# A change to a kernel

A Trainium2 kernel in Tile for eight cores. Each change is traced through the code before it is run; then its result is given, and at the end why.

## The inputs

From the reference program:

~~~python
kernel_name = 'mk_adj_ffn_d2_adj_r2_4f2064'
~~~

The reference program's inputs, by name, type and shape, before any split over the cores:

~~~text
x: bfloat16 [2048, 512]
adj: bfloat16 [2048, 2048]
L0_gnn_W_seq: bfloat16 [512, 512]
L0_gnn_a1: bfloat16 [32]
L0_gnn_a2: bfloat16 [32]
L0_gnn_W_out: bfloat16 [512, 512]
L0_gnn_b_out: bfloat16 [512]
L0_ffn_gate_w: bfloat16 [512, 8]
L0_ffn_w_gate: bfloat16 [8, 512, 384]
L0_ffn_w_up: bfloat16 [8, 512, 384]
L0_ffn_w_down: bfloat16 [8, 384, 512]
L1_ffn_Wr: bfloat16 [512, 8]
L1_ffn_br: bfloat16 [8]
L1_ffn_W1: bfloat16 [8, 512, 2048]
L1_ffn_b1: bfloat16 [8, 2048]
L1_ffn_W2: bfloat16 [8, 2048, 512]
L1_ffn_b2: bfloat16 [8, 512]
~~~

## The kernel

This version passes the check below. Parts that the changes do not touch are left out, as marked.

~~~python
from contextlib import ExitStack
import numpy as np
import ml_dtypes
import concourse.bass as bass
import concourse.tile as tile
from concourse import mybir
F32 = mybir.dt.float32
BF16 = mybir.dt.bfloat16
FP16 = mybir.dt.float16
I32 = mybir.dt.int32
U32 = mybir.dt.uint32
AF = mybir.ActivationFunctionType
OP = mybir.AluOpType
AX = mybir.AxisListType
# ... lines 15 to 17 left out
N, D, H, DH = 2048, 512, 16, 32
E, I0, HID, CAP = 8, 384, 2048, 512
# ... lines 20 to 30 left out
def _consts():
# ... lines 32 to 53 left out
    ix = np.zeros((128, 16, 3))
# ... lines 55 to 60 left out
    off, arrs, at = {}, [], 0
# ... lines 62 to 65 left out
    return np.concatenate(arrs, axis=1).astype(ml_dtypes.bfloat16), off
def kernel(tc, ins, outs, dbg=None):
# ... lines 68 to 80 left out
        tc.sbuf_pool(name="cst", bufs=1) as cst,
        tc.sbuf_pool(name="res", bufs=1) as res,
        tc.sbuf_pool(name="sm", bufs=2) as sm,
        tc.sbuf_pool(name="w0", bufs=1) as w0,
# ... lines 85 to 87 left out
    ):
# ... lines 89 to 95 left out
        def C(k):
            o, n = coff[k]
            return cp[:, o : o + n]
        ident = C("ident")
        wseq = w0.tile([128, 4, D], BF16, name="wseq")
        nc.sync.dma_start(out=wseq[:], in_=ins["L0_gnn_W_seq"][:, :].rearrange("(k p) n -> p k n", p=128))
        adjR = w0.tile([128, 2, N], BF16, name="adjR")
# ... lines 103 to 105 left out
        adjC = w0.tile([128, 16, 256], BF16, name="adjC")
        gw = cst.tile([128, 4, E], BF16, name="gw")
        wr = cst.tile([128, 4, E], BF16, name="wr")
        br = cst.tile([128, E], BF16, name="br")
        wg, wu, wd = [], [], []
        wm = moe_w.enter_context(tc.sbuf_pool(name="wm", bufs=1, side="right"))
        for e in range(E):
            wg.append(wm.tile([128, 4, I0], BF16, name=f"wg{e}"))
            wu.append(wm.tile([128, 4, I0], BF16, name=f"wu{e}"))
            wd.append(wm.tile([128, 3, D], BF16, name=f"wd{e}"))
        b1r = cst.tile([16, 128], BF16, name="b1r")
        b2b = cst.tile([128, D], BF16, name="b2b")
        ohe = cst.tile([128, E], F32, name="ohe")
        zero = cst.tile([128, 1024], BF16, name="zero")
# ... lines 120 to 149 left out
        onef = cst.tile([1, 1], F32, name="onef")
        nc.gpsimd.memset(onef[:], 1.0)
        mhalf = cst.tile([128, 2], F32, name="mhalf")
# ... lines 153 to 158 left out
        iotaS = cst.tile([128, 128], FP16, name="iotaS")
# ... lines 160 to 163 left out
        def send(cc, i, dst, src, **pattern):
            inc = cc.remote_dma_broadcast_einops(dst, src, remote_sem=cc.sems[i], **pattern)
            cc.wait_inc(cc.sems[i], inc, acquire=[dst])
        AG = "R p f -> S p R f"
        class Norm:
            def __init__(self, chunks):
                self.chunks = chunks
                self.st = sm.tile([128, 2, chunks, 6], F32, name=f"ln_st{chunks}")
                self.mv = sm.tile([128, 2, 2], F32, name="ln_mv")
                self.rs = sm.tile([128, 2], F32, name="ln_rs")
            def stats(self, a, c, src):
                nc.vector.bn_stats(out=self.st[:, a, c, :], in_=src)
            def finish(self, a, deg=None):
                nc.vector.bn_aggr(out=self.mv[:, a, :], in_=self.st[:, a, :, :].rearrange("p c s -> p (c s)"))
                ve = sm.tile([128, 1], F32, name="ln_ve", bufs=4)
                if deg is None:
                    nc.vector.tensor_scalar(out=ve[:], in0=self.mv[:, a, 1:2], scalar1=EPS, scalar2=None, op0=OP.add)
                else:
                    nc.vector.tensor_scalar(out=ve[:], in0=self.mv[:, a, 1:2], scalar1=EPS, scalar2=deg, op0=OP.add, op1=OP.mult)
                nc.gpsimd.tensor_tensor(out=self.rs[:, a : a + 1], in0=ve[:], in1=mhalf[:, 0:1], op=OP.pow)
            def apply(self, a, src, dst):
                nc.vector.tensor_scalar(
                    out=dst, in0=src, scalar1=self.mv[:, a, 0:1], scalar2=self.rs[:, a : a + 1], op0=OP.subtract, op1=OP.mult,
                )
        def transpose_rows(src, dst, a, psp, on_act, tpb=2):
            pt = psp.tile([128, 4, 128], BF16, name="tp", bufs=tpb)
# ... lines 190 to 195 left out
        def top2(lg, sel, wt, after_sel=None):
            v8 = sm.tile([128, 2, 8], F32, name="t2_v")
            ix = sm.tile([128, 2, 8], U32, name="t2_i")
            ixf = sm.tile([128, 2, 2], F32, name="t2_f")
            d = sm.tile([128, 2, 1], F32, name="t2_d")
            g = sm.tile([128, 2, 2], F32, name="t2_g")
            oh = sm.tile([128, 2, 2, 8], F32, name="t2_o")
            for a in range(2):
                nc.vector.max(out=v8[:, a, :], in_=lg[:, a, :])
            for a in range(2):
                nc.vector.max_index(out=ix[:, a, :], in_max=v8[:, a, :], in_values=lg[:, a, :])
            nc.vector.tensor_tensor(out=d[:], in0=v8[:, :, 1:2], in1=v8[:, :, 0:1], op=OP.subtract)
            nc.gpsimd.tensor_tensor(out=g[:, :, 1:2], in0=ebase[:].rearrange("p (a o) -> p a o", o=1), in1=d[:], op=OP.pow)
            nc.vector.tensor_copy(out=ixf[:], in_=ix[:, :, 0:2])
            for j in range(2):
                nc.vector.tensor_tensor(
                    out=oh[:, :, j, :], in0=iota8[:].rearrange("p (o e) -> p o e", o=1).to_broadcast([128, 2, 8]),
                    in1=ixf[:, :, j : j + 1].to_broadcast([128, 2, 8]), op=OP.is_equal,
                )
            if sel is not None:
                nc.vector.tensor_tensor(out=sel, in0=oh[:, :, 0, :], in1=oh[:, :, 1, :], op=OP.add)
                after_sel()
            nc.vector.tensor_scalar(out=g[:, :, 0:1], in0=g[:, :, 1:2], scalar1=1.0, scalar2=None, op0=OP.add)
            nc.vector.reciprocal(out=g[:, :, 0:1], in_=g[:, :, 0:1])
            nc.vector.tensor_tensor(out=oh[:, :, 1, :], in0=oh[:, :, 1, :], in1=g[:, :, 1:2].to_broadcast([128, 2, 8]), op=OP.mult)
            nc.vector.tensor_tensor(out=oh[:, :, 1, :], in0=oh[:, :, 1, :], in1=oh[:, :, 0, :], op=OP.add)
            nc.vector.tensor_tensor(out=wt, in0=oh[:, :, 1, :], in1=g[:, :, 0:1].to_broadcast([128, 2, 8]), op=OP.mult)
        def warm(psp, n, tag="warm", bufs=1):
            w = psp.tile([128, 512], F32, name=tag, bufs=bufs)
            for _ in range(n):
                nc.tensor.matmul(w[:], lhsT=zero[:, 0:128], rhs=zero[:, 0:512], start=True, stop=True)
        def exact_attention(accM, accC, Vall):
            with tc.sbuf_pool(name="fb", bufs=1) as fb, tc.psum_pool(name="pf", bufs=1) as pf:
                av = fb.tile([128, 2, 32], BF16, name="av")
                for i, k in enumerate(("L0_gnn_a1", "L0_gnn_a2")):
                    nc.sync.dma_start(out=av[:, i, :], in_=ins[k][:].rearrange("(o d) -> o d", o=1).to_broadcast([128, 32]))
# ... lines 232 to 238 left out
                hi = fb.tile([128, 2, D], BF16, name="hi")
                hiT = fb.tile([128, 8, 128], BF16, name="hiT")
                s3 = fb.tile([128, 48], BF16, name="s3")
                def project(src):
                    ln = Norm(1)
                    ln.stats(0, 0, src)
                    ln.finish(0)
                    ln.apply(0, src, tmp)
                    nc.vector.tensor_copy(out=hi[:, 0, :], in_=tmp)
                    nc.vector.tensor_tensor(out=hi[:, 1, :], in0=tmp, in1=hi[:, 0, :], op=OP.subtract)
                    pt = pf.tile([128, 8, 128], BF16, name="pt")
                    for k in range(8):
                        nc.tensor.transpose(out=pt[:, k, :], in_=hi[:, k // 4, k % 4 * 128 : k % 4 * 128 + 128], identity=ident)
                    nc.scalar.copy(out=hiT[:], in_=pt[:])
                    sq = pf.tile([128, D], F32, name="sq")
# ... lines 254 to 256 left out
                def score(sq, i, dst):
                    nc.vector.tensor_tensor(
                        out=tmp.rearrange("p (h c) -> p h c", h=H), in0=sq[:].rearrange("p (h c) -> p h c", h=H),
                        in1=av[:, i : i + 1, :].to_broadcast([128, H, DH]), op=OP.mult,
                    )
                    nc.vector.tensor_reduce(out=dst, in_=tmp.rearrange("p (h c) -> p h c", h=H), axis=AX.X, op=OP.add)
                with tc.For_i(0, 16, 1) as b:
                    xb = fb.tile([128, D], BF16, name="xb")
                    nc.sync.dma_start(out=xb[:], in_=ins["x"][bass.ds(b * 128, 128), :])
                    sq = project(xb[:])
                    nc.scalar.copy(out=seqb[:, bass.ds(b * D, D)], in_=sq[:])
                    score(sq, 0, s1[:, bass.ds(b * H, H)])
# ... lines 269 to 273 left out
                    pt = pf.tile([128, 8, 128], BF16, name="pt")
                    nc.tensor.transpose(out=pt[0:48, 0, :], in_=s3[:], identity=ident)
                    nc.scalar.copy(out=s2T[:, bass.ds(b * 128, 128)], in_=pt[0:48, 0, :])
                mh = fb.tile([48, 16], F32, name="mh")
                nc.vector.tensor_tensor(out=mh[:], in0=ident[0:48, 0:16], in1=ident[0:48, 16:32], op=OP.add)
                nc.vector.tensor_tensor(out=mh[:], in0=mh[:], in1=ident[0:48, 32:48], op=OP.add)
                P = hi[:].rearrange("p a f -> p (a f)")
                res_ = fb.tile([128, 2 * VW], F32, name="res_")
                adjF = adjR[:].rearrange("p a n -> p (a n)")
                with tc.For_i(0, H, 1) as h:
                    one = fb.tile([48, 128], BF16, name="one")
                    nc.vector.tensor_scalar(out=one[:], in0=C("ones")[0:48, :], scalar1=mh[:, bass.ds(h, 1)], scalar2=None, op0=OP.mult)
                    with tc.For_i(0, 2, 1) as ib:
                        for c in range(4):
                            cs = slice(c * 512, (c + 1) * 512)
                            ps = pf.tile([128, 512], F32, name="ps")
                            nc.tensor.matmul(ps[:], lhsT=one[:], rhs=s2T[:, cs], start=True, stop=True)
                            nc.vector.tensor_scalar(out=S[:, cs], in0=ps[:], scalar1=s1[:, bass.ds((2 * pid + ib) * H + h, 1)], scalar2=None, op0=OP.add)
                            nc.vector.scalar_tensor_tensor(out=S[:, cs], in0=S[:, cs], scalar=0.2, in1=S[:, cs], op0=OP.mult, op1=OP.max)
                            nc.vector.tensor_scalar(out=tmp, in0=adjF[:, bass.ds(ib * N + c * 512, 512)], scalar1=65500.0, scalar2=-65500.0, op0=OP.mult, op1=OP.add)
                            nc.vector.tensor_tensor(out=S[:, cs], in0=S[:, cs], in1=tmp, op=OP.add)
                        m = fb.tile([128, 4], F32, name="m")
                        nc.vector.tensor_reduce(out=m[:, 0:1], in_=S[:], axis=AX.X, op=OP.max)
                        nc.vector.tensor_scalar(out=m[:, 1:2], in0=m[:, 0:1], scalar1=-1.0, scalar2=None, op0=OP.mult)
                        for c in range(2):
                            nc.scalar.activation(out=P, in_=S[:, c * 1024 : (c + 1) * 1024], func=AF.Exp, bias=m[:, 1:2], accum_out=m[:, 2 + c : 3 + c])
                            pt = pf.tile([128, 8, 128], BF16, name="pt")
                            for q in range(8):
                                nc.tensor.transpose(out=pt[:, q, :], in_=P[:, q * 128 : (q + 1) * 128], identity=ident)
                            nc.vector.tensor_copy(out=PT[:, 8 * c : 8 * c + 8, :], in_=pt[:])
                        po = pf.tile([128, DH], F32, name="po")
                        for b in range(16):
                            nc.tensor.matmul(po[:], lhsT=PT[:, b, :], rhs=seqb[:, bass.ds(h * DH + b * D, DH)], start=(b == 0), stop=(b == 15))
                        nc.vector.tensor_copy(out=res_[:, bass.ds(ib * VW + h * 33, 32)], in_=po[:])
                        nc.vector.tensor_tensor(out=res_[:, bass.ds(ib * VW + h * 33 + 32, 1)], in0=m[:, 2:3], in1=m[:, 3:4], op=OP.add)
                for ib in range(2):
                    nc.vector.tensor_copy(out=accM[ib][:, 0:495], in_=res_[:, ib * VW : ib * VW + 495])
                    nc.vector.tensor_copy(out=accC[:, ib * 33 : ib * 33 + 33], in_=res_[:, ib * VW + 495 : ib * VW + VW])
        x1 = res.tile([128, 2, D], F32, name="x1")
        x2 = res.tile([128, 2, D], F32, name="x2")
        x3 = res.tile([128, 2, D], F32, name="x3")
        adjT = res.tile([128, 16, 256], BF16, name="adjT")
        dinv = res.tile([128, 2], F32, name="dinv")
        dgs = res.tile([128, 2], F32, name="dgs")
        xm1 = x2
        moT = late.enter_context(tc.sbuf_pool(name="moT", bufs=1))
# ... lines 320 to 325 stand in the diff
            R = ga.tile([128, 6, 256], BF16, name="R")
            with (
                tc.psum_pool(name="p0", bufs=1) as p0,
                tc.sbuf_pool(name="gp", bufs=1) as gp,
                tc.collective(replica_groups=GROUPS, shared_outs=[FT[:], Vall[:]], sems=2) as cc,
            ):
                xn = gp.tile([128, 2, D], BF16, name="xn")
                xnT = gp.tile([128, 4, 256], BF16, name="xnT")
                ln = Norm(1)
                for a in range(2):
                    ln.stats(a, 0, x0[:, a, :])
                    ln.finish(a)
                warm(p0, 12, "sq", 2)
                nc.scalar.activation(out=xm1[:], in_=x0[:], func=AF.Copy, bias=-1.0)
                A1 = gp.tile([128, 4, 128], BF16, name="A1")
                A2 = gp.tile([128, 4, 128], BF16, name="A2")
                mA = C("mA").rearrange("p (k c) -> p k c", k=4)
# ... lines 343 to 348 left out
                nc.tensor.matmul(ac[:, 0:2], lhsT=C("rep")[0:32, :], rhs=a12[:], start=True, stop=True)
                acs = gp.tile([128, 2], F32, name="acs")
                nc.vector.tensor_copy(out=acs[:], in_=ac[:, 0:2])
                nc.vector.tensor_scalar(out=A2[:], in0=mA, scalar1=acs[:, 1:2], scalar2=None, op0=OP.mult)
                nc.vector.tensor_scalar(out=A1[:], in0=mA, scalar1=acs[:, 0:1], scalar2=None, op0=OP.mult)
                nc.vector.tensor_copy(out=mDf[:], in_=C("mD"))
                degp = ga.tile([128, 8], F32, name="degp")
                rmx = ga.tile([128, 256], BF16, name="rmx")
                def rowmax(c0, c1):
                    nc.vector.tensor_reduce(
                        out=degp[:, c0:c1], in_=adjR[:, 0, c0 * 256 : c1 * 256].rearrange("p (c f) -> p c f", f=256), axis=AX.X, op=OP.max,
                    )
                seqT = gp.tile([128, 4, 256], BF16, name="seqT")
                for cb in range(4):
                    ps = p0.tile([128, 256], F32, name="sT", bufs=2)
                    for k in range(4):
                        nc.tensor.matmul(ps[:], lhsT=wseq[:, k, cb * 128 : (cb + 1) * 128], rhs=xnT[:, k, :], start=(k == 0), stop=(k == 3))
                    if cb % 2:
                        nc.scalar.copy(out=seqT[:, cb, :], in_=ps[:])
                    else:
                        nc.vector.tensor_copy(out=seqT[:, cb, :], in_=ps[:])
# ... lines 370 to 382 left out
                sq = p0.tile([128, D], F32, name="sq", bufs=2)
                for k in range(4):
                    nc.tensor.matmul(sq[:], lhsT=xnT[:, k, 0:128], rhs=wseq[:, k, :], start=(k == 0), stop=(k == 3))
                sqs.append(sq)
# ... lines 387 to 394 left out
                sq = p0.tile([128, D], F32, name="sq", bufs=2)
                for k in range(4):
                    nc.tensor.matmul(sq[:], lhsT=xnT[:, k, 128:256], rhs=wseq[:, k, :], start=(k == 0), stop=(k == 3))
                sqs.append(sq)
                def adj_transpose(q, on_act):
                    pt = p0.tile([128, 4, 128], BF16, name="tp", bufs=3)
                    for bb in range(2):
                        b = q * 2 + bb
                        for a in range(2):
                            nc.tensor.transpose(out=pt[:, 2 * bb + a, :], in_=adjR[:, a, b * 128 : (b + 1) * 128], identity=ident)
                    dst = adjT[:, 2 * q : 2 * q + 2, :].rearrange("p b i -> p (b i)")
                    src = pt[:].rearrange("p k i -> p (k i)")
                    if on_act:
                        nc.scalar.copy(out=dst, in_=src)
                    else:
                        nc.vector.tensor_copy(out=dst, in_=src)
                for a in range(2):
                    v = pay[:, a, :].rearrange("p (h c) -> p h c", h=H)
                    nc.vector.tensor_tensor(
                        out=v[:, :, 0:32], in0=sqs[a][:].rearrange("p (h c) -> p h c", h=H),
                        in1=es[:, a, :].rearrange("p (h o) -> p h o", o=1).to_broadcast([128, H, DH]), op=OP.mult,
# ... lines 416 to 425 left out
                wt = p0.tile([128, D], F32, name="sq", bufs=2)
                def fill(n):
                    for _ in range(n):
                        nc.tensor.matmul(wt[:], lhsT=zero[:, 0:128], rhs=zero[:, 0:512], start=True, stop=True)
# ... lines 430 to 451 left out
            with tc.psum_pool(name="pa", bufs=1, reuse_waits="tile") as pa:
                gq = gat.enter_context(tc.sbuf_pool(name="gq", bufs=2))
                pz = gat.enter_context(tc.psum_pool(name="pz", bufs=2, reuse_waits="tile"))
# ... lines 455 to 459 left out
                def acc(ib, h):
                    return accM[ib][:, h * 33 : h * 33 + 33]
                def zmm(dst, m, b):
                    g, sl = (m % 2, 2 * (m // 2)) if m < 6 else (2, 2 * (m - 6))
# ... lines 464 to 481 left out
                def plain(b):
                    for ib in range(2):
                        nc.tensor.matmul(
                            accM[ib][:, 0 : NACT * 33], lhsT=adjT[:, b, ib * 128 : (ib + 1) * 128], rhs=Vb[:, b, 0 : NACT * 33],
                            start=False, stop=False, skip_group_check=True,
                        )
                def mul(eng, Q, T, b, t):
                    eng.tensor_tensor(
                        out=Q[:, 4 * t : 4 * t + 4, :], in0=T[:, 4 * t : 4 * t + 4, :],
                        in1=adjT[:, b : b + 1, :].to_broadcast([128, 4, 256]), op=OP.mult,
                    )
                prev = None
                for b in range(17):
                    if b < 16:
                        T = gq.tile([128, NACT, 256], BF16, name="T")
                        Q = gq.tile([128, 14, 256], BF16, name="Q")
                    for t in range(3):
                        if b < 16:
# ... lines 500 to 507 left out
                            if b == 0:
                                for _ in range((1, 0, 1)[t]):
                                    nc.tensor.matmul(
                                        accM[0][:] if t else spare, lhsT=zero[:, 0:128], rhs=zero[:, 0:512], start=(t == 0), stop=(t == 0), skip_group_check=True,
                                    )
                            if b:
                                nc.tensor.matmul(accM[t % 2][:], lhsT=zero[96:128, 0:128], rhs=zero[96:128, 0:512], start=False, stop=False, skip_group_check=True)
                            if b == 0 and t == 1:
                                for ib in range(2):
                                    nc.tensor.matmul(accM[ib][:], lhsT=zero[:, 0:128], rhs=zero[:, 0:512], start=True, stop=False, skip_group_check=True)
# ... lines 518 to 520 left out
                            if t != 1:
                                nc.vector.scalar_tensor_tensor(
                                    out=Qx[:, b, :, :] if c else Q[:, 12:14, :], in0=zc[:], scalar=1.0,
                                    in1=adjT[:, b : b + 1, :].to_broadcast([128, 2, 256]), op0=OP.max, op1=OP.mult,
                                )
                        if t == 0 and prev is not None:
                            mul(nc.vector, prev[0], prev[1], b - 1, 2)
# ... lines 528 to 531 left out
                        if t == 1 and 2 <= b <= 8:
                            c = b - 1
                            nc.gpsimd.tensor_tensor(
                                out=rmx[:], in0=adjR[:, 1, 0:256] if c == 1 else rmx[:], in1=adjR[:, 1, c * 256 : (c + 1) * 256], op=OP.add,
                            )
                        if t == 1 and b in (1, 2):
                            op = (OP.max, OP.min)[b - 1]
                            nc.vector.tensor_reduce(
                                out=ext[:, b + 1 : b + 2], in_=Vall[:].rearrange("p r (a h c) -> p r a h c", a=2, c=33)[:, :, :, :, 32], axis=AX.XYZ, op=op,
                            )
                        if t == 1 and b == 3:
                            for i, (bound, op) in enumerate(((31.0, OP.is_gt), (-31.0, OP.is_lt), (7.75, OP.is_gt), (-7.75, OP.is_lt))):
                                nc.gpsimd.tensor_scalar(out=bad[:, i : i + 1], in0=ext[:, i : i + 1], scalar1=float(np.exp(bound)), scalar2=None, op0=op)
                        if t == 2 and b == 10:
                            nc.vector.tensor_reduce(out=bad[:, 4:5], in_=degp[:], axis=AX.X, op=OP.max)
                            nc.vector.tensor_reduce(out=bad[:, 5:6], in_=rmx[:], axis=AX.X, op=OP.max)
                            nc.vector.tensor_scalar(out=bad[:, 4:6], in0=bad[:, 4:6], scalar1=0.5, scalar2=None, op0=OP.is_lt)
                        if t == 0 and b == 11:
                            bsum = ga.tile([128, 1], F32, name="bsum")
                            nc.gpsimd.tensor_tensor(out=bad[:, 0:3], in0=bad[:, 0:3], in1=bad[:, 3:6], op=OP.add)
                            nc.gpsimd.tensor_tensor(out=bsum[:], in0=bad[:, 0:1], in1=bad[:, 1:2], op=OP.add)
                            nc.gpsimd.tensor_tensor(out=bsum[:], in0=bsum[:], in1=bad[:, 2:3], op=OP.add)
                            brow = ga.tile([1, 128], F32, name="brow")
                            late_loads2(brow, bsum)
                            flag = ga.tile([1, 1], I32, name="flag")
                        if t == 1 and b == 14:
                            nc.vector.tensor_reduce(out=brow[:, 0:1], in_=brow[:], axis=AX.X, op=OP.max)
                            nc.vector.tensor_copy(out=flag[:], in_=brow[:, 0:1])
                        if t == 1 and b == 15:
                            unsafe = nc.values_load(
                                flag[:], engines=[mybir.EngineType.PE, mybir.EngineType.DVE, mybir.EngineType.Activation, mybir.EngineType.Pool, mybir.EngineType.SP],
                                min_val=0, max_val=768, skip_runtime_bounds_check_because="it is only compared with zero",
                            )
                        if prev is not None:
                            if t == 0:
                                plain(b - 1)
                                if b == 16:
                                    nc.tensor.matmul(accC, lhsT=zero[:, 0:128], rhs=zero[:, 0:512], start=True, stop=False, skip_group_check=True)
                                    attn15(range(15))
                            elif t == 1:
                                attn(prev[0], b - 1, (12, 13, 14, 4, 5, 6, 7))
                                if b == 16:
                                    attn15((15,))
                            else:
                                attn(prev[0], b - 1, (0, 1, 2, 3, 8, 9, 10, 11))
                    prev = (Q, T) if b < 16 else None
                gat.close()
                with tc.If(unsafe != 0, preferred_fallthrough_block=False):
                    exact_attention(accM, accC, Vall)
                with tc.psum_pool(name="p1", bufs=1) as p1, tc.sbuf_pool(name="gb", bufs=1) as gb:
# ... lines 582 to 588 stand in the diff
                    def fill(n):
                        for _ in range(n):
                            nc.tensor.matmul(wt[:], lhsT=zero[:, 0:128], rhs=zero[:, 0:512], start=True, stop=True)
                    fill(2)
                    for a in range(2):
                        nc.tensor.matmul(os_[a][:], lhsT=C("ones")[0:1, :], rhs=bout[:], start=True, stop=False)
                    for ib in range(2):
                        rc = sm.tile([128, 16], F32, name="rc")
                        v = accM[ib][:, 0:495].rearrange("p (h c) -> p h c", h=15)
                        nc.vector.reciprocal(out=rc[:, 0:15], in_=v[:, :, 32])
                        nc.vector.reciprocal(out=rc[:, 15:16], in_=accC[:, ib * 33 + 32 : ib * 33 + 33])
                        nc.vector.tensor_tensor(
                            out=hid[:, ib, 0:480].rearrange("p (h c) -> p h c", h=15), in0=v[:, :, 0:32],
                            in1=rc[:, 0:15].rearrange("p (h o) -> p h o", o=1).to_broadcast([128, 15, 32]), op=OP.mult,
                        )
                        nc.vector.tensor_scalar(out=hid[:, ib, 480:512], in0=accC[:, ib * 33 : ib * 33 + 32], scalar1=rc[:, 15:16], scalar2=None, op0=OP.mult)
                        transpose_rows(hid[:, ib, :], hT, ib, p1, ib == 0)
                    for a in range(2):
                        o = os_[a]
                        for k in range(4):
                            nc.tensor.matmul(o[:], lhsT=hT[:, k, a * 128 : (a + 1) * 128], rhs=wout[:, k, :], start=False, stop=(k == 3))
                        nc.scalar.activation(out=rl[:, a, :], in_=o[:], func=AF.Relu)
                        nc.scalar.activation(out=x3[:, a, :], in_=o[:], func=AF.Exp)
                        nc.gpsimd.tensor_tensor(out=rl[:, a, :], in0=rl[:, a, :], in1=xm1[:, a, :], op=OP.add)
                    nc.scalar.activation(out=pre[:], in_=mhalf[:], func=AF.Silu)
                    def elu(a):
                        nc.vector.scalar_tensor_tensor(out=x1[:, a, :], in0=x3[:, a, :], scalar=1.0, in1=rl[:, a, :], op0=OP.min, op1=OP.add)
                    elu(0)
                    ln.stats(0, 0, x1[:, 0, :])
                    elu(1)
# ... lines 619 to 625 stand in the diff
                    dump("hid", hid[:])
        dump("x1", x1[:])
        w1 = late.enter_context(tc.sbuf_pool(name="w1", bufs=1))
        W1 = w1.tile([128, 4, HID], BF16, name="W1")
        nc.sync.dma_start(out=W1[:], in_=ins["L1_ffn_W1"][0].rearrange("(k p) n -> p k n", p=128))
        W2 = w1.tile([128, 16, D], BF16, name="W2")
        nc.sync.dma_start(out=W2[:], in_=ins["L1_ffn_W2"][0].rearrange("(k p) n -> p k n", p=128))
# ... lines 633 to 701 stand in the diff
        Zg = [fe.tile([128, 8, D], BF16, name=f"Zg{hf}") for hf in range(2)]
        zt = [fe.tile([128, 2, 256], BF16, name=f"zt{hf}") for hf in range(2)]
        table = dr.tile([8 * 128, 2 * D], BF16, name="table")
        selA = [fe.tile([8, 8, 256], BF16, name=f"selA{i}") for i in range(2)]
        block = ExitStack()
        cc = block.enter_context(tc.collective(
            replica_groups=GROUPS, shared_outs=[U[0][:], U[1][:], Zg[0][:], Zg[1][:], table[:], selA[0][:], selA[1][:]], sems=7,
        ))
        for a in range(2):
            ln2.finish(a, dgs[:, a : a + 1])
        for hf in range(2):
            for a in range(2):
                ln2.apply(a, x2[:, a, hf * 256 : (hf + 1) * 256], u[hf][:, a, :])
            send(cc, hf, U[hf][:], u[hf][:].rearrange("p a c -> p (a c)"), repeat=AG)
        ln3 = Norm(2)
        with tc.psum_pool(name="p6", bufs=1) as p6:
            zps = [p6.tile([128, 512], F32, name=f"zp{i}") for i in range(4)]
            yps = [p6.tile([128, 512], F32, name=f"yp{i}") for i in range(4)]
            for _ in range(24):
                nc.tensor.matmul(yps[3][:], lhsT=zero[:, 0:128], rhs=zero[:, 0:512], start=True, stop=True)
            for hf in range(2):
                Ub = U[hf][:].rearrange("p r (a c) -> p (r a) c", a=2)
                for a in range(2):
                    zp = zps[2 * hf + a][:, 0:256]
                    nc.tensor.matmul(zp, lhsT=C("two"), rhs=u[hf][:, a, :], start=True, stop=False)
                    for b in range(16):
                        nc.tensor.matmul(zp, lhsT=sym[:, b, a * 128 : (a + 1) * 128], rhs=Ub[:, b, :], start=False, stop=(b == 15))
                    if a:
                        nc.scalar.activation(out=zt[hf][:, a, :], in_=zp, func=AF.Copy, scale=hd[:, a : a + 1])
                    else:
                        nc.vector.tensor_scalar(out=zt[hf][:, a, :], in0=zp, scalar1=hd[:, a : a + 1], scalar2=None, op0=OP.mult)
                if hf:
                    nc.scalar.activation(out=pre[:], in_=mhalf[:], func=AF.Gelu)
                send(cc, 2 + hf, Zg[hf][:], zt[hf][:].rearrange("p a c -> p (a c)"), repeat=AG)
            for hf in range(2):
                Zb = Zg[hf][:].rearrange("p r (a c) -> p (r a) c", a=2)
                for a in range(2):
                    yp = yps[2 * hf + a][:, 0:256]
                    for b in range(16):
                        nc.tensor.matmul(yp, lhsT=adjT[:, b, a * 128 : (a + 1) * 128], rhs=Zb[:, b, :], start=(b == 0), stop=(b == 15))
                    cs = slice(hf * 256, (hf + 1) * 256)
                    nc.vector.tensor_tensor(out=x3[:, a, cs], in0=yp, in1=x2[:, a, cs], op=OP.add)
                    ln3.stats(a, hf, x3[:, a, cs])
# ... lines 745 to 747 left out
        if True:
            row = fe.tile([128, 2, D], BF16, name="row")
# ... lines 750 to 752 left out
            with tc.psum_pool(name="p7", bufs=1) as p7:
# ... lines 754 to 756 left out
                st_ = [p7.tile([8, 256], F32, name=f"st{i}") for i in range(2)]
                swb = fe.tile([128, 2, 16], BF16, name="swb")
                pl = p7.tile([128, 2, E], F32, name="pl7", bufs=1)
                for a in range(2):
                    for k in range(4):
                        nc.tensor.matmul(pl[:, a, :], lhsT=xT4[:, k, a * 128 : (a + 1) * 128], rhs=wr[:, k, :], start=(k == 0), stop=(k == 3))
                lg = sm.tile([128, 2, E], F32, name="lg")
                nc.vector.tensor_tensor(out=lg[:], in0=pl[:], in1=br[:].rearrange("p (o e) -> p o e", o=1).to_broadcast([128, 2, E]), op=OP.add)
                def share(i):
                    for a in range(2):
                        nc.tensor.matmul(st_[i][:, a * 128 : (a + 1) * 128], lhsT=swb[:, a, 8 * i : 8 * i + 8], rhs=ident, start=True, stop=True)
                    nc.scalar.copy(out=selT[i][:], in_=st_[i][:])
                    send(cc, 5 + i, selA[i][:], selT[i][:], repeat="R e t -> S e R t")
                warm(p7, 4)
                top2(lg[:], swb[:, :, 0:8], swb[:, :, 8:16], lambda: share(0))
# ... lines 772 to 774 left out
            xg = fe.tile([128, 4, D], BF16, name="xg")
            gate = fe.tile([128, 4], F32, name="gate")
            idg = fe.tile([128, 4], I32, name="idg")
            ids = fe.tile([128, 4], I32, name="ids")
            with tc.psum_pool(name="p8", bufs=1) as p8:
                se = [p8.tile([128, 16], F32, name=f"se{i}") for i in range(2)]
                def own(i):
                    sf = selA[i][:].rearrange("e r t -> e (r t)")
                    for b in range(16):
                        nc.tensor.matmul(se[i][:, b : b + 1], lhsT=sf[:, b * 128 : (b + 1) * 128], rhs=ohb[:], start=True, stop=True)
                own(0)
                seb = fe.tile([128, 16], BF16, name="seb")
                nc.scalar.copy(out=seb[:], in_=se[0][:])
                nc.vector.tensor_tensor_scan(out=csb[:, 1:17], data0=se[0][:], data1=C("ones")[:, 0:16], initial=0.0, op0=OP.add, op1=OP.bypass)
                rk = p8.tile([128, 16], F32, name="rk")
                nc.tensor.matmul(rk[:], lhsT=C("tri"), rhs=seb[:], start=True, stop=False)
                nc.tensor.matmul(rk[:], lhsT=C("ones"), rhs=csb[:, 0:16], start=False, stop=True)
                own(1)
                nc.scalar.copy(out=ixg[:, :, 3:4], in_=se[1][:].rearrange("p (b o) -> p b o", o=1))
                slot = fe.tile([128, 16], F32, name="slot")
                nc.vector.scalar_tensor_tensor(out=slot[:], in0=rk[:], scalar=1.0, in1=seb[:], op0=OP.add, op1=OP.mult)
                ge = fe.tile([128, 16, 5], F32, name="ge")
                nc.vector.tensor_tensor(
                    out=ge[:], in0=slot[:].rearrange("p (b o) -> p b o", o=1).to_broadcast([128, 16, 5]),
# ... lines 799 to 850 left out
            with tc.psum_pool(name="p9", bufs=1) as p9:
# ... lines 852 to 872 left out
                def w2(hf, s):
                    cs = slice(hf * 256, (hf + 1) * 256)
# ... lines 875 to 877 left out
                        nc.tensor.matmul(py, lhsT=C("ones")[0:1, :], rhs=b2b[0:1, cs], start=True, stop=False)
# ... lines 879 to 893 left out
                ov = out[:, :].rearrange("(r a p) (h f) -> h a p r f", a=2, p=128, h=2)
# ... lines 895 to 903 left out
                def pairs(a):
                    cs = slice(a * 256, (a + 1) * 256)
# ... lines 906 to 927 left out
~~~

## The check

Each version is built for the chip and then run in the instruction-level simulator with its race detector on. The run must end, and the outputs must be finite and agree with the reference within bounds. A version can fail by a data race, a semaphore race, a deadlock, NaN or inf, wrong values, a read of memory that it has not written, or a refusal by the build. The simulator fills memory that was never written with NaN and refuses most reads of bytes that still belong to an earlier tile. Tile gives a tile its slot at its first write; tiles of one tag take their slots in the order in which the code first writes them, while other ready work may be reordered; a deadlock over slots is found when the kernel is built. The race detector takes semaphore waits and drains, with what follows from them, as order. Queue order serves between TensorE's matmuls and transposes, except in the row-tile case below; on another engine it does not order a compute instruction's write after an earlier compute instruction's read, whatever the distance. It also counts as data races, when nothing orders them, two engines on one PSUM bank and 32-partition quadrant, reads included; two matmuls from different row tiles of one tiling mode into one bank and quadrant; and two Pool instructions in which different Q7 cores both read or both write the same 16 partitions, the cores being counted from each operand's start partition. A wait on an engine's compute instruction covers its earlier compute instructions. Most reads of SBUF or PSUM bytes last written under another tensor's name are refused, padding included.

## Change 1, to the kernel above

~~~diff
--- before.py
+++ after.py
@@ -320,6 +320,7 @@
         sym = moT.tile([128, 16, 256], BF16, name="sym")
         xT = moT.tile([128, 4, 256], BF16, name="xT")
         late.enter_context(tc.manual_schedule(engines={mybir.EngineType.PE, mybir.EngineType.DVE, mybir.EngineType.Activation, mybir.EngineType.Pool}))
+        xn2 = adjR[:, 0, 0 : 2 * D].rearrange("p (a f) -> p a f", a=2)
         with tc.sbuf_pool(name="ga", bufs=1) as ga, ExitStack() as gat:
             Vall = ga.tile([128, 8, 2 * VW], BF16, name="Vall")
             FT = ga.tile([128, 8, 256], BF16, name="FT")
@@ -582,7 +583,6 @@
                     hid = gb.tile([128, 2, D], BF16, name="hid")
                     hT = gb.tile([128, 4, 256], BF16, name="hT")
                     rl = gb.tile([128, 2, D], F32, name="rl")
-                    xn2 = gb.tile([128, 2, D], BF16, name="xn2")
                     ln = Norm(1)
                     os_ = [p1.tile([128, D], F32, name="o", bufs=2) for _ in range(2)]
                     wt = p1.tile([128, 512], F32, name="warm")
@@ -619,7 +619,7 @@
                     ln.finish(0)
                     ln.stats(1, 0, x1[:, 1, :])
                     ln.finish(1)
-                    fill(15)
+                    fill(18)
                     for a in range(2):
                         ln.apply(a, x1[:, a, :], xn2[:, a, :])
                         transpose_rows(xn2[:, a, :], xT, a, p1, a == 0)
@@ -633,69 +633,171 @@
         U = [w1.tile([128, 8, D], BF16, name=f"U{hf}") for hf in range(2)]
         u = [w1.tile([128, 2, 256], BF16, name=f"u{hf}") for hf in range(2)]
         hd = w1.tile([128, 2], F32, name="hd")
+        ENG = [mybir.EngineType.PE, mybir.EngineType.DVE, mybir.EngineType.Activation, mybir.EngineType.Pool, mybir.EngineType.SP]
         with tc.sbuf_pool(name="mq", bufs=3) as mq:
             cw = mq.tile([128, 2, E], F32, name="cw", bufs=1)
-            with tc.psum_pool(name="p3", bufs=4) as p3, tc.psum_pool(name="p4", bufs=2) as p4:
-                with tc.psum_pool(name="p2", bufs=1) as p2:
-                    pl = p2.tile([128, 2, E], F32, name="pl", bufs=1)
-                    lg = sm.tile([128, 2, E], F32, name="lg")
-                    prev = None
-                    ln2 = Norm(1)
-                    def down(e, aT):
+            sel = mq.tile([128, 2, E], BF16, name="sel", bufs=1)
+            slot = mq.tile([128, 2, E], F32, name="slot", bufs=1)
+            over = mq.tile([1, 2], F32, name="over", bufs=1)
+            flag2 = mq.tile([1, 1], I32, name="flag2", bufs=1)
+            ln2 = Norm(1)
+            def onehot(sl, wt, G, Gw):
+                for a in range(2):
+                    nc.vector.tensor_scalar(out=G[:, a, :], in0=iotaS[:], scalar1=sl(a), scalar2=None, op0=OP.is_equal)
+                for a in range(2):
+                    nc.vector.tensor_scalar(out=Gw[:, a, :], in0=iotaS[:], scalar1=sl(a), scalar2=wt(a), op0=OP.is_equal, op1=OP.mult)
+            def gather(G, ps, xg_):
+                for k in range(4):
+                    for a in range(2):
+                        nc.tensor.matmul(ps[:, k * 128 : (k + 1) * 128], lhsT=xn2[:, a, k * 128 : (k + 1) * 128], rhs=G[:, a, :], start=(a == 0), stop=(a == 1))
+                nc.scalar.copy(out=xg_[:].rearrange("p k s -> p (k s)"), in_=ps[:])
+            def gate_up(g, u_, xg_, sg, aT, pg, pu):
+                for ps, w in ((pg, g), (pu, u_)):
+                    for ic in range(3):
+                        for k in range(4):
+                            nc.tensor.matmul(ps[:, ic * 128 : (ic + 1) * 128], lhsT=w[:, k, ic * 128 : (ic + 1) * 128], rhs=xg_[:, k, :], start=(k == 0), stop=(k == 3))
+                nc.scalar.activation(out=sg[:], in_=pg[:, 0:384], func=AF.Silu)
+                nc.vector.tensor_tensor(out=aT[:].rearrange("p i s -> p (i s)"), in0=pu[:, 0:384], in1=sg[:], op=OP.mult)
+            def down_s(w, aT, ps, ys):
+                for ic in range(3):
+                    nc.tensor.matmul(ps[:], lhsT=aT[:, ic, :], rhs=w[:, ic, :], start=(ic == 0), stop=(ic == 2))
+                nc.vector.tensor_copy(out=ys[:], in_=ps[:])
+            def spread(Gw, pt, P):
+                for a in range(2):
+                    nc.tensor.transpose(out=pt[:, a * 128 : (a + 1) * 128], in_=Gw[:, a, :], identity=ident)
+                nc.scalar.copy(out=P[:].rearrange("p a t -> p (a t)"), in_=pt[:, 0:256])
+            with tc.psum_pool(name="p3", bufs=3) as p3, tc.psum_pool(name="p4", bufs=2) as p4, tc.psum_pool(name="p2", bufs=1) as p2:
+                acc2 = [p2.tile([128, D], F32, name=f"acc{a}") for a in range(2)]
+                def bank():
+                    return p2.tile([128, 512], F32, name="misc")
+                pl = bank()
+                for a in range(2):
+                    for k in range(4):
+                        nc.tensor.matmul(pl[:, 8 * a : 8 * a + 8], lhsT=xT[:, k, a * 128 : (a + 1) * 128], rhs=gw[:, k, :], start=(k == 0), stop=(k == 3))
+                lg = sm.tile([128, 2, E], F32, name="lg")
+                nc.vector.tensor_copy(out=lg[:].rearrange("p a e -> p (a e)"), in_=pl[:, 0:16])
+                aT0 = mq.tile([128, 3, 256], BF16, name="aT0", bufs=1)
+                gus = []
+                def dense(ic):
+                    gu = p3.tile([128, 2, 256], F32, name="gu")
+                    cs = slice(ic * 128, (ic + 1) * 128)
+                    for j, w in ((0, wg[0]), (1, wu[0])):
+                        for k in range(4):
+                            nc.tensor.matmul(gu[:, j, :], lhsT=w[:, k, cs], rhs=xT[:, k, :], start=(k == 0), stop=(k == 3))
+                    sg = mq.tile([128, 256], BF16, name="sg")
+                    nc.scalar.activation(out=sg[:], in_=gu[:, 0, :], func=AF.Silu)
+                    gus.append((gu, sg))
+                def act0(ic):
+                    gu, sg = gus[ic]
+                    nc.vector.tensor_tensor(out=aT0[:, ic, :], in0=gu[:, 1, :], in1=sg[:], op=OP.mult)
+                dense(0)
+                dense(1)
+                def lists():
+                    rk = bank()
+                    nc.tensor.matmul(rk[:, 0:8], lhsT=C("tri"), rhs=sel[:, 0, :], start=True, stop=True)
+                    nc.tensor.matmul(rk[:, 8:16], lhsT=C("ones"), rhs=sel[:, 0, :], start=True, stop=False)
+                    nc.tensor.matmul(rk[:, 8:16], lhsT=C("tri"), rhs=sel[:, 1, :], start=False, stop=True)
+                    for a in range(2):
+                        nc.tensor.matmul(rk[:, 16:24], lhsT=C("ones"), rhs=sel[:, a, :], start=(a == 0), stop=(a == 1))
+                    nc.vector.scalar_tensor_tensor(
+                        out=slot[:].rearrange("p a e -> p (a e)"), in0=rk[:, 0:16], scalar=1.0, in1=sel[:].rearrange("p a e -> p (a e)"), op0=OP.add, op1=OP.mult,
+                    )
+                    nc.vector.tensor_reduce(out=over[:, 0:1], in_=rk[0:1, 17:24], axis=AX.X, op=OP.max)
+                    nc.vector.tensor_scalar(out=over[:, 1:2], in0=over[:, 0:1], scalar1=128.5, scalar2=None, op0=OP.is_gt)
+                    nc.vector.tensor_copy(out=flag2[:], in_=over[:, 1:2])
+                top2(lg[:], sel[:], cw[:], lists)
+                act0(0)
+                st = {}
+                def first(e):
+                    G = mq.tile([128, 2, 128], BF16, name="G")
+                    Gw = mq.tile([128, 2, 128], BF16, name="Gw")
+                    xg_ = mq.tile([128, 4, 128], BF16, name="xg_")
+                    onehot(lambda a: slot[:, a, e : e + 1], lambda a: cw[:, a, e : e + 1], G, Gw)
+                    gather(G, p4.tile([128, 512], F32, name="y"), xg_)
+                    st[e] = dict(Gw=Gw, xg=xg_)
+                def last_(e):
+                    ys = st[e]["ys"]
+                    for a in range(2):
+                        nc.tensor.matmul(acc2[a][:], lhsT=st[e]["P"][:, a, :], rhs=ys[:], start=(e == 1), stop=(e == E - 1))
+                def mid(e):
+                    st[e]["ys"] = mq.tile([128, D], BF16, name="ys")
+                    down_s(wd[e], st[e]["aT"], p4.tile([128, 512], F32, name="y"), st[e]["ys"])
+                dense(2)
+                act0(1)
+                act0(2)
+                first(1)
+                for a in range(2):
+                    y = p4.tile([128, D], F32, name="y")
+                    for ic in range(3):
+                        nc.tensor.matmul(y[:], lhsT=aT0[:, ic, a * 128 : (a + 1) * 128], rhs=wd[0][:, ic, :], start=(ic == 0), stop=(ic == 2))
+                    nc.vector.scalar_tensor_tensor(out=x2[:, a, :], in0=y[:], scalar=cw[:, a, 0:1], in1=x1[:, a, :], op0=OP.mult, op1=OP.add)
+                for e in range(1, E + 2):
+                    if e + 1 < E:
+                        first(e + 1)
+                    if e < E:
+                        st[e]["aT"] = mq.tile([128, 3, 128], BF16, name="aT")
+                        sg = mq.tile([128, 384], BF16, name="sgs")
+                        gate_up(wg[e], wu[e], st[e]["xg"], sg, st[e]["aT"], p3.tile([128, 512], F32, name="gu"), p3.tile([128, 512], F32, name="gu"))
+                        st[e]["P"] = mq.tile([128, 2, 128], BF16, name="P")
+                        spread(st[e]["Gw"], bank()[:].bitcast(BF16), st[e]["P"])
+                    if 1 <= e <= 4:
+                        for q in range(4 * e - 4, 4 * e):
+                            nc.vector.tensor_tensor(out=sym[:, q, :], in0=adjC[:, q, :], in1=adjT[:, q, :], op=OP.add)
+                    if e == 5:
+                        ohp = bank()[0:8, 0:1]
+                        nc.tensor.matmul(ohp, lhsT=ohe[0:1, :], rhs=onef[:], start=True, stop=True)
+                        ohb = w1.tile([8, 1], BF16, name="ohb")
+                        nc.vector.tensor_copy(out=ohb[:], in_=ohp)
+                        ixg = w1.tile([128, 16, 4], F32, name="ixg")
+                        nc.vector.tensor_copy(out=ixg[:, :, 0:3], in_=C("ix").rearrange("p (b c) -> p b c", c=3))
+                        csb = w1.tile([128, 17], BF16, name="csb")
+                        nc.vector.memset(csb[:, 0:1], 0.0)
+                        lim = w1.tile([128, 5], F32, name="lim")
+                        for k in range(5):
+                            nc.vector.memset(lim[:, k : k + 1], 128.0 * k)
+                    if e == 6:
+                        more = nc.values_load(flag2[:], engines=ENG, min_val=0, max_val=1, skip_runtime_bounds_check_because="it is only compared with zero")
+                        dg = bank()
                         for a in range(2):
-                            y = p4.tile([128, D], F32, name="y")
-                            for ic in range(3):
-                                nc.tensor.matmul(y[:], lhsT=aT[:, ic, a * 128 : (a + 1) * 128], rhs=wd[e][:, ic, :], start=(ic == 0), stop=(ic == 2))
-                            src = x1 if e == 0 else x2
-                            nc.vector.scalar_tensor_tensor(out=x2[:, a, :], in0=y[:], scalar=cw[:, a, e : e + 1], in1=src[:, a, :], op0=OP.mult, op1=OP.add)
-                            if e == E - 1:
-                                ln2.stats(a, 0, x2[:, a, :])
-                    for e in range(E):
-                        aT = mq.tile([128, 3, 256], BF16, name="aT")
-                        for ic in range(3):
-                            gu = p3.tile([128, 2, 256], F32, name="gu")
-                            cs = slice(ic * 128, (ic + 1) * 128)
-                            for k in range(4):
-                                nc.tensor.matmul(gu[:, 0, :], lhsT=wg[e][:, k, cs], rhs=xT[:, k, :], start=(k == 0), stop=(k == 3))
-                            for k in range(4):
-                                nc.tensor.matmul(gu[:, 1, :], lhsT=wu[e][:, k, cs], rhs=xT[:, k, :], start=(k == 0), stop=(k == 3))
-                            sg = mq.tile([128, 256], BF16, name="sg")
-                            nc.scalar.activation(out=sg[:], in_=gu[:, 0, :], func=AF.Silu)
-                            nc.vector.tensor_tensor(out=aT[:, ic, :], in0=gu[:, 1, :], in1=sg[:], op=OP.mult)
-                        if e == 0:
-                            for a in range(2):
-                                for k in range(4):
-                                    nc.tensor.matmul(pl[:, a, :], lhsT=xT[:, k, a * 128 : (a + 1) * 128], rhs=gw[:, k, :], start=(k == 0), stop=(k == 3))
-                            nc.vector.tensor_copy(out=lg[:], in_=pl[:])
-                            top2(lg[:], None, cw[:])
-                        if 1 <= e <= 4:
-                            for q in range(4 * e - 4, 4 * e):
-                                nc.vector.tensor_tensor(out=sym[:, q, :], in0=adjC[:, q, :], in1=adjT[:, q, :], op=OP.add)
-                        if e == 6:
-                            dg = p2.tile([128, 2], F32, name="dg", bufs=1)
-                            for a in range(2):
-                                for b in range(16):
-                                    nc.tensor.matmul(dg[:, a : a + 1], lhsT=sym[:, b, a * 128 : (a + 1) * 128], rhs=C("ones")[:, 0:1], start=(b == 0), stop=(b == 15))
-                            nc.vector.tensor_scalar(out=dgs[:], in0=dg[:], scalar1=0.5, scalar2=1.0, op0=OP.mult, op1=OP.add)
-                            nc.gpsimd.tensor_tensor(out=dinv[:], in0=dgs[:], in1=mhalf[:], op=OP.pow)
-                            nc.gpsimd.tensor_scalar(out=hd[:], in0=dinv[:], scalar1=0.5, scalar2=None, op0=OP.mult)
-                        if e == 5:
-                            dg = p2.tile([128, 2], F32, name="dg", bufs=1)
-                            ohp = dg[0:8, 0:1]
-                            nc.tensor.matmul(ohp, lhsT=ohe[0:1, :], rhs=onef[:], start=True, stop=True)
-                            ohb = w1.tile([8, 1], BF16, name="ohb")
-                            nc.vector.tensor_copy(out=ohb[:], in_=ohp)
-                            ixg = w1.tile([128, 16, 4], F32, name="ixg")
-                            nc.vector.tensor_copy(out=ixg[:, :, 0:3], in_=C("ix").rearrange("p (b c) -> p b c", c=3))
-                            csb = w1.tile([128, 17], BF16, name="csb")
-                            nc.vector.memset(csb[:, 0:1], 0.0)
-                            lim = w1.tile([128, 5], F32, name="lim")
-                            for k in range(5):
-                                nc.vector.memset(lim[:, k : k + 1], 128.0 * k)
-                        if prev is not None:
-                            down(*prev)
-                        prev = (e, aT)
-                    down(*prev)
+                            for b in range(16):
+                                nc.tensor.matmul(dg[:, a : a + 1], lhsT=sym[:, b, a * 128 : (a + 1) * 128], rhs=C("ones")[:, 0:1], start=(b == 0), stop=(b == 15))
+                        nc.vector.tensor_scalar(out=dgs[:], in0=dg[:, 0:2], scalar1=0.5, scalar2=1.0, op0=OP.mult, op1=OP.add)
+                        nc.gpsimd.tensor_tensor(out=dinv[:], in0=dgs[:], in1=mhalf[:], op=OP.pow)
+                        nc.gpsimd.tensor_scalar(out=hd[:], in0=dinv[:], scalar1=0.5, scalar2=None, op0=OP.mult)
+                    if 1 <= e - 1 < E:
+                        mid(e - 1)
+                    if 1 <= e - 2 < E:
+                        last_(e - 2)
+                for a in range(2):
+                    nc.vector.tensor_tensor(out=x2[:, a, :], in0=acc2[a][:], in1=x2[:, a, :], op=OP.add)
+                    ln2.stats(a, 0, x2[:, a, :])
+            with tc.If(more != 0, preferred_fallthrough_block=False):
+                with tc.sbuf_pool(name="ov", bufs=1) as ov, tc.psum_pool(name="pv", bufs=1) as pv:
+                    sl2 = ov.tile([128, 2 * E], F32, name="sl2")
+                    nc.vector.tensor_scalar(out=sl2[:], in0=slot[:].rearrange("p a e -> p (a e)"), scalar1=-128.0, scalar2=None, op0=OP.add)
+                    cwf = cw[:].rearrange("p a e -> p (a e)")
+                    wts = [ov.tile([128, k, n], BF16, name=f"ow{i}") for i, (k, n) in enumerate(((4, I0), (4, I0), (3, D)))]
+                    with tc.For_i(1, E, 1) as e:
+                        for w, k in zip(wts, ("gate", "up", "down")):
+                            nc.sync.dma_start(out=w[:], in_=ins[f"L0_ffn_w_{k}"][bass.ds(e, 1), :, :].rearrange("o (k p) i -> p (o k) i", p=128))
+                        G = ov.tile([128, 2, 128], BF16, name="oG")
+                        Gw = ov.tile([128, 2, 128], BF16, name="oGw")
+                        xg_ = ov.tile([128, 4, 128], BF16, name="oxg")
+                        aT = ov.tile([128, 3, 128], BF16, name="oaT")
+                        sg = ov.tile([128, 384], BF16, name="osg")
+                        ys = ov.tile([128, D], BF16, name="oys")
+                        P = ov.tile([128, 2, 128], BF16, name="oP")
+                        onehot(lambda a: sl2[:, bass.ds(a * E + e, 1)], lambda a: cwf[:, bass.ds(a * E + e, 1)], G, Gw)
+                        gather(G, pv.tile([128, 512], F32, name="v0"), xg_)
+                        gate_up(wts[0], wts[1], xg_, sg, aT, pv.tile([128, 512], F32, name="v1"), pv.tile([128, 512], F32, name="v2"))
+                        spread(Gw, pv.tile([128, 512], F32, name="v3")[:].bitcast(BF16), P)
+                        down_s(wts[2], aT, pv.tile([128, 512], F32, name="v4"), ys)
+                        for a in range(2):
+                            y = pv.tile([128, 512], F32, name=f"v{5 + a}")
+                            nc.tensor.matmul(y[:], lhsT=P[:, a, :], rhs=ys[:], start=True, stop=True)
+                            nc.vector.tensor_tensor(out=x2[:, a, :], in0=y[:], in1=x2[:, a, :], op=OP.add)
+                    for a in range(2):
+                        ln2.stats(a, 0, x2[:, a, :])
         moe_w.close()
         dump("x2", x2[:])
         fe = late.enter_context(tc.sbuf_pool(name="fe", bufs=1))
~~~

### Trace

1. The hunks, in the diff's order.
 - Hunk 1: `xn2` becomes a view of `adjR[:, 0, 0 : 2 * D]`, 1024 bf16 columns seen as [128,2,512].
 - Hunk 2: the `gb` tile `xn2` is removed.
 - Hunk 3: `fill(15)` becomes `fill(18)`.
 - Hunk 4: the MoE block is rewritten. Expert 0 stays dense. Experts 1 to 7 gather at most 128 tokens each with one-hot matmuls, and a conditional block `tc.If(more != 0 ...)` serves the rest. New SBUF tags in `mq` (bufs 3 unless given): sel, slot, over, flag2, aT0, G, Gw, xg_, ys, sgs, P. PSUM: `p3` gu×3, `p4` y×2, `p2` acc0, acc1, misc. New pools `ov` and `pv` stand inside the If.

2. Alias of `adjR`. Does anyone still need row 0 when `ln.apply` writes `xn2`? The printed readers are `rowmax`, `adj_transpose`, the `rmx` sums (row 1) and `adjF` in `exact_attention`; all stand before the write. `sym` reads `adjC` and `adjT`. The bytes keep the name adjR, so no foreign-name read arises, and Tile orders writes after tracked readers. This closes for the printed lines.

3. `fill(18)` writes `wt` three more times with start and stop set, on the same engine and tile. Nothing reads it. Closed.

4. PSUM banks. 3 + 2 + 3 = 8 in the main part. In the If those pools have closed, and v0 to v6 take 7. Every tile is at most 512 fp32, one bank.

5. Accumulation flags. `rk[:, 8:16]` opens with start, adds `tri` on block 1, and only then does the 16:24 group start. The Trainium skill says a starting matmul clears bits over the whole bank, not data, so the finished columns 0 to 15 survive. The groups in `gather` and `gate_up` also run one after another. `acc2` opens at e=1 and closes at e=7, each in its own bank, which no other tile shares. No partial sum is lost.

6. Slots under the written order, gu first. dense(0), (1), (2) take slots 0, 1, 2. For e=1, pg takes 0 (freed by `act0(0)`) and pu takes 1 (freed by `act0(1)`); both come earlier. For e=2, pg takes 2 and pu takes 0, freed by the Silu of e=1. The y tag: gather(1) slot 0, dense y slots 1 and 0, gather(2) slot 1; each previous reader is already written. No cycle.

7. Slots of long-lived tiles. P1, P2, P3 are written at e=1, 2, 3; `last_(1)` at the end of e=3 frees P1 before P4 at e=4. ys1 is written at e=2, ys2 at e=3, ys3 at e=4, after `last_(1)`. aT1 is read by `mid(1)` at e=2. Gw and xg_ run one expert ahead of their use, and G is read by the `gather` of the same `first`, so three slots suffice. The last trips e=8 and e=9 only run `mid(7)`, `last_(6)` and `last_(7)`. The misc bank alternates pl, rk, spread, ohp, dg, each read before the next write is issued. No deadlock is seen.

8. Numbers. `slot = (rk+1)*sel` is one-based, and zero for unselected tokens. `iotaS` is filled on lines left out; with values 1 to 128 the match is exact, and `sl2` covers 129 to 256. Unselected tokens carry weight 0 in `cw`. `over` takes the maximum count of experts 1 to 7 against 128.5. Expert 0 writes x2 from x1, then acc2 is added. The result is consistent with the old sum, with weights rounded to bf16.

9. Operands. The transpose writes bf16 through a bf16 view of a PSUM bank, matching the dtype of `Gw`. DVE instructions each have at most one PSUM tensor input. Pool touches only SBUF (`dinv`, `hd`). `flag2` is written by DVE before `values_load`. These raise nothing.

10. SBUF space inside the If, in bytes per partition. Which pools are open? `wm` closes only at `moe_w.close()`, after the block; `w0`, `res`, `moT`, `w1` and `mq` are open as well; `ov` is nested in `mq`.
 - wm: 8 × (3072 + 3072 + 3072) = 73,728.
 - w0 as printed: wseq 4096 + adjR 8192 + adjC 8192 = 20,480.
 - res: 3 × 4096 + 8192 + 16 = 20,496.
 - moT: 8192 + 2048 = 10,240.
 - w1: W1 16,384, W2 16,384, U 16,384, u 2048, hd 8, ixg, csb, lim and ohb about 312: 51,520.
 Subtotal 176,464.

11. New `mq`: cw 64, sel 32, slot 64, over 8, flag2 4, aT0 1536, sg 1536, G 1536, Gw 1536, xg_ 3072, ys 3072, aT 2304, sgs 2304, P 1536: 18,604. The old pool held about 6,200. Running sum 195,068.

12. `ov`: three weights of 3072 = 9216; oG 512, oGw 512, oxg 1024, oaT 768, osg 768, oys 1024, oP 512, sl2 64: 14,400. Sum 209,468, with `cst` and `sm` still missing.
 - cst, printed tiles: zero 2048, b2b 1024, b1r 256, iotaS 256, gw and wr 128, small ones about 60. The constants used by name add ident, tri, ones, two, rep at 256 each, mA 1024 and ix 96: 2400. Together about 6,170.
 - sm: about 1,200 with two buffers.
 Total about 216,800, and left-out tiles can only add.

13. The limit. The Trainium skill's SBUF page gives 224 KiB active less 16 KiB of descriptor scratch, about 208 KiB = 212,992. The If block stands about 3,800 above it. Without `ov` the sum is about 202,400 and fits, so the old block at about 190,000 agrees with a passing build. If the scratch were not reserved, 229,376 would hold it; no printed line shows that.

14. Weighing. Order, slots, banks and values close on the printed lines. The space sum exceeds the usable size from printed shapes alone, on every schedule and whether or not the branch is taken, since allocation happens at build. The forecast is a refusal for lack of SBUF when `ov` opens; the remaining doubt is the exact limit.

Verdict before the run: the build refuses it (chance of passing: 36 in 100).

### Result

The version was refused by the build.

~~~text
ValueError: Not enough space for pool "ov" with 14.0625 kb per partition, max_allocated=0 in MemoryType.SB. There was 2.375 kb per partition left
Pool allocated at kernel.py:775
~~~

## Trying a fix

Steps 10 to 13 found this: `ov` asks for 14.0625 kb where 2.375 kb is left, 11.6875 kb short. The temporaries of `mq` hold 18 KiB, although the If reads only `cw` and `slot`. They need a pool that closes before the If.

~~~diff
--- before.py
+++ after.py
@@ -635,10 +635,10 @@
         hd = w1.tile([128, 2], F32, name="hd")
         ENG = [mybir.EngineType.PE, mybir.EngineType.DVE, mybir.EngineType.Activation, mybir.EngineType.Pool, mybir.EngineType.SP]
-        with tc.sbuf_pool(name="mq", bufs=3) as mq:
-            cw = mq.tile([128, 2, E], F32, name="cw", bufs=1)
-            sel = mq.tile([128, 2, E], BF16, name="sel", bufs=1)
-            slot = mq.tile([128, 2, E], F32, name="slot", bufs=1)
-            over = mq.tile([1, 2], F32, name="over", bufs=1)
-            flag2 = mq.tile([1, 1], I32, name="flag2", bufs=1)
+        with tc.sbuf_pool(name="mk", bufs=1) as mk:
+            cw = mk.tile([128, 2, E], F32, name="cw", bufs=1)
+            sel = mk.tile([128, 2, E], BF16, name="sel", bufs=1)
+            slot = mk.tile([128, 2, E], F32, name="slot", bufs=1)
+            over = mk.tile([1, 2], F32, name="over", bufs=1)
+            flag2 = mk.tile([1, 1], I32, name="flag2", bufs=1)
             ln2 = Norm(1)
             def onehot(sl, wt, G, Gw):
@@ -667,5 +667,5 @@
                     nc.tensor.transpose(out=pt[:, a * 128 : (a + 1) * 128], in_=Gw[:, a, :], identity=ident)
                 nc.scalar.copy(out=P[:].rearrange("p a t -> p (a t)"), in_=pt[:, 0:256])
-            with tc.psum_pool(name="p3", bufs=3) as p3, tc.psum_pool(name="p4", bufs=2) as p4, tc.psum_pool(name="p2", bufs=1) as p2:
+            with tc.psum_pool(name="p3", bufs=3) as p3, tc.psum_pool(name="p4", bufs=2) as p4, tc.psum_pool(name="p2", bufs=1) as p2, tc.sbuf_pool(name="mq", bufs=3) as mq:
                 acc2 = [p2.tile([128, D], F32, name=f"acc{a}") for a in range(2)]
                 def bank():
~~~

Closing `mq` returns 18,432 bytes, so 20.375 KiB meets the 14.0625 KiB of `ov` and leaves 6.3125 KiB. The main part holds the same tiles as before. Every `ov` tile is written in full before it is read, and `gq` followed by `fb` already shows this reuse before an If. The remaining risk is a fault that the refusal hid: the dynamic weight DMA, the conditional writes to `x2`, or the values of `iotaS` on left-out lines. Chance of passing: 70 in 100.

The patched version passed the check.

The run confirms that the shortage is gone and that the check finds no second fault behind it. Whether the drawn inputs make `more` nonzero is not printed, so the run may not have executed the body of the If. The patched version was not run on a chip. The figures of 2.375 kb left and 11.6875 kb short come from the message; steps 10 to 13 had estimated a shortage of about 3,800 bytes. The patch cures the fault. It keeps every part of the change, but gives up separate bytes: where `ov` reuses those of `mq`, its writes must wait for the earlier uses. That `fb` reuses bytes of `gq` was a guess, since only the closing and opening are printed.

## Why change 1 failed

The deciding rule comes from the message: a pool opens only if the space per partition left by the pools still open holds it. Opening `ov` inside the If does not help, because the space is reserved when the kernel is built, whether or not the branch is taken.

Before the change no pool opened at this place and `mq` held 6208 bytes. The change added 12,396 bytes to it; without them about 14,828, unpadded, would have remained, just enough for `ov`.

On a chip. The build refuses this version, so no program exists and nothing reaches a chip.

The trace in hindsight. The forecast was right. Steps 10 to 13 decided it, and the passing run of the patched version agrees with them: it differs only in that the five small tiles stand in `mk` and that `mq`, with its temporaries, closes before the If.

Step 12 is false where "The constants used by name add ident, tri, ones, two, rep at 256 each, mA 1024 and ix 96: 2400": `C("mD")` is also used by name and is missing; its width is not printed.

Against the 208 KiB limit assumed in step 13, the message implies 210,560 bytes in use before `ov` and 224,960 needed, where the trace had about 202,400 and 216,800. Left-out tiles and padding likely make the difference. Whatever the exact limit, the doubt of step 13 is settled: `ov` did not fit. The constant widths and the start value of `iotaS` rested on left-out lines.

To carry over. When a change opens a new SBUF pool, add its bytes to those of every pool still open there, counting the `bufs` copies of each tag, those that the same change added included.
